# A change to a kernel

A Trainium2 kernel in raw Bass. Each change is traced through the code before it is run; then its result is given, and at the end why.

## The inputs

From the reference program:

~~~python
kernel_name = 'mk_lm_tower_d1_tok_ids1024_r4_e9320c'
~~~

The reference program's inputs, by name, type and shape:

~~~text
x: int32 [8, 1024]
L0_tok_embed: float32 [65536, 64]
L0_tok_proj_w: float32 [256, 64]
L0_tok_scale: float32 []
L0_attn_Wq_down: float32 [256, 1024]
L0_attn_Wk_down: float32 [256, 1024]
L0_attn_Wv_down: float32 [256, 1024]
L0_attn_Wq_up_c: float32 [64, 8]
L0_attn_Wq_up_e: float32 [64, 8]
L0_attn_Wk_up_c: float32 [64, 8]
L0_attn_Wk_up_e: float32 [64, 8]
L0_attn_Wv_up: float32 [64, 16]
L0_attn_Wc: float32 [256, 256]
L0_ffn_gate_w: float32 [8, 256]
L0_ffn_we_gate: float32 [8, 256, 256]
L0_ffn_we_up: float32 [8, 256, 256]
L0_ffn_we_down: float32 [8, 256, 256]
L0_ffn_ws_gate: float32 [512, 256]
L0_ffn_ws_up: float32 [512, 256]
L0_ffn_ws_down: float32 [256, 512]
~~~

## The kernel

This version passes the check below. Parts that the changes do not touch are left out, as marked.

~~~python
from contextlib import ExitStack
import numpy as np
import concourse.bass as bass
from concourse import mybir
ALU = mybir.AluOpType
ACT = mybir.ActivationFunctionType
AX = mybir.AxisListType
F32 = mybir.dt.float32
BF16 = mybir.dt.bfloat16
F32R = mybir.dt.float32r
I32 = mybir.dt.int32
U32 = mybir.dt.uint32
P = 128
BANK = 512
B, T, C = 8, 1024, 256
N = B * T
DIM = 64
H, DH, HALF = 16, 16, 8
LAT = 64
KT = C // P
TILES = T // P
ALLT = N // P
# ... lines 23 to 25 left out
UH = 4
# ... lines 27 to 31 left out
E, EI, TOPK = 8, 256, 2
CAP = 2560
SH = 512
CH = 512
QC = CAP // CH
# ... lines 37 to 39 left out
class Steps:
    def __init__(self, sem, names, free=1):
        self.sem, self.free, self.per = sem, free, len(names)
        self.at = {name: n + 1 for n, name in enumerate(names)}
# ... lines 44 to 49 stand in the diff
        return run * self.per + (self.per + self.free)
class Moves:
    def __init__(self, sem, per=1, free=1):
        self.sem, self.per, self.free = sem, per, free
    def by(self, run, n=None):
        return run * (16 * self.per) + 16 * (self.free + (self.per if n is None else n))
    def before(self, run):
        return self.by(run, 0)
def prepare(nc, io, keep):
    with ExitStack() as ctx:
        sb = lambda name, shape, dt=F32: ctx.enter_context(nc.sbuf_tensor(name, shape, dt))
        sem = lambda name: ctx.enter_context(nc.semaphore(name))
# ... lines 62 to 67 left out
        identf = sb("identf_p", [P, P])
        down_t = sb("down_t", [P, 3, H // 2, C])
        up = sb("up", [P, 3, 2, 3 * HALF])
        ps = ctx.enter_context(nc.psum_tensor("ps_prepare", [P, 8, BANK], F32))
# ... lines 72 to 77 left out
        def _(sp):
# ... lines 79 to 87 left out
        def _(dve):
# ... lines 89 to 127 left out
            for m in range(2):
                for half in range(2):
                    at = up[LAT * half:LAT * (half + 1), m, half]
                    ts(at[:, DH:DH + HALF:2], at[:, HALF + 1:DH:2], -1.0, None, ALU.mult).then_inc(up_rot, 1)
                    nc.vector.tensor_copy(at[:, DH + 1:DH + HALF:2], at[:, HALF:DH:2]).then_inc(up_rot, 1)
            for m in range(3):
                for ct in range(KT):
                    n = m * KT + ct
                    dve.wait_ge(eff_made, n + 1)
                    src = ps[:, 1 + n, 0:H * 3 * HALF].rearrange("p (h y d) -> p h y d", y=3, d=HALF)
                    if m < 2:
                        dst = keep["w_qk"][:, ct, m].rearrange("p y (d h) -> p h y d", d=HALF)
                        ts(dst, src, DH ** -0.5 if m == 0 else 1.0, None, ALU.mult)
                    else:
                        dst = keep["w_v"][:, ct].rearrange("p (h y d) -> p h y d", h=H, d=HALF)
                        nc.vector.tensor_copy(dst, src[:, :, 0:2, :])
        @block.tensor
        def _(pe):
# ... lines 146 to 168 left out
def alone(eng, sem, value, waited):
    eng.wait_ge(sem, value)
    if not isinstance(value, int):
        eng.sem_inc(waited, 1)
def at_first(x):
    return isinstance(x, int) and x == 0
def towers(nc, io, keep):
    with ExitStack() as ctx:
        sb = lambda name, shape, dt=F32: ctx.enter_context(nc.sbuf_tensor(name, shape, dt))
        sem = lambda name: ctx.enter_context(nc.semaphore(name))
        st = ctx.enter_context(nc.psum_tensor("st", [P, 4, BANK], F32))
        sm = ctx.enter_context(nc.psum_tensor("sm", [P, 3, BANK], F32))
        pv = ctx.enter_context(nc.psum_tensor("pv", [P, BANK], F32))
        identf, maskf = sb("identf", [P, P]), sb("maskf", [P, P])
        identb, maskb = sb("identb", [P, P], BF16), sb("maskb", [P, P], BF16)
        proj, scale = sb("proj", [P, C]), sb("scale", [P, 1])
        w_out, w_gate = sb("w_out", [P, KT, C]), sb("w_gate", [P, KT, E])
# ... lines 186 to 188 left out
        h = sb("h", [P, TILES, C])
        x2 = sb("x2", [P, TILES, C])
        stats, mv = sb("stats", [P, TILES, 6]), sb("mv", [P, TILES, 2])
        var, lnv, rstd, tmp = (sb(n, [P, TILES]) for n in ("var", "lnv", "rstd", "tmp"))
# ... lines 193 to 201 stand in the diff
        rot, rot_b = sb("rot", [P, BANK]), sb("rot_b", [P, BANK])
        v_next = sb("v_next", [P, TILES, H, DH])
        v = sb("v", [P, TILES, H * VW + DH])
        qa, ka = sb("qa", [P, UB, UH, T], BF16), sb("ka", [P, UB, UH, T], BF16)
        prob = sb("prob", [P, 4, 2, BANK])
        mx = sb("mx", [P, UH, len(MAX_BLOCKS)])
# ... lines 208 to 214 stand in the diff
        qk = [f"{a}{s}" for s in range(4) for a in ("c", "e", "r")]
        f_pe = Steps(sem("front_pe"), ["et0", "et1", "h0", "h1", "h2", "h3", "x0", "x1", "x2", "x3"] + qk
                     + [f"v{k}" for k in range(4)])
        f_act = Steps(sem("front_act"), ["et0", "et1", "h0", "h1", "h2", "h3", "ln", "rs", "x0", "x2"]
# ... lines 219 to 226 left out
        h_stored = Moves(sem("h_stored"))
# ... lines 228 to 238 left out
        a_mask = Steps(sem("masked"), [f"{2 * s + p}" for s in DIAG for p in range(2)])
        a_pv = Steps(sem("summed"), [f"{s}" for s in range(NS)], free=2)
        a_out = Steps(sem("sums_kept"), ["0", "1"])
        b_pe = Steps(sem("back_pe"), [f"yt{t}" for t in range(TILES)] + [f"z{n}" for n in range(4)]
                     + [f"w{k}" for k in range(4)] + [f"p{n}" for n in range(4)] + ["gate"])
# ... lines 244 to 252 stand in the diff
            if q < 2 and not at_first(b):
                return b_dve, b_act, b - 1, h, x2
# ... lines 255 to 257 left out
        def in_order(eng, front1, norm, front2, maxima, attend, between, back):
            front1(0)
            norm(f_dve, f_act, 0, hx, hx)
            front2(0)
            front1(1)
            norm(f_dve, f_act, 1, hx, hx)
            maxima()
            front2(1)
            def batch(b, left):
                for q in range(UB):
                    attend(UB * b + q, b, q, UB - 1 - q + UB * left)
                    if q == 1:
                        between(b - 1, None if at_first(b) else b - 1, b + 2 if left > 1 else None)
                back(b, left > 0)
                if left > 1:
                    front2(b + 2)
            batch(0, 2)
            with eng.Fori(1, B - 2) as b:
                batch(b, 2)
            batch(B - 2, 1)
            batch(B - 1, 0)
            norm(b_dve, b_act, B - 1, h, x2)
# ... lines 280 to 293 stand in the diff
                             ones[:].unsqueeze(1).to_broadcast([PARTS, UH * TILES, P])).then_inc(ones_loaded, 16)
            rows = lambda name, b: keep[name].rearrange("(b t p) c -> b p t c", p=P, t=TILES)[b]
            def front1(b):
                alone(sp, f_act.sem, f_act.by("h3", b), waited_sp)
                sp.dma_start(rows("h", b), hx[:]).then_inc(h_stored.sem, 16)
            def front2(b):
# ... lines 300 to 327 left out
            def attend(u, b, q, left):
# ... lines 329 to 341 left out
            def between(_, old, new):
                if old is not None:
                    alone(sp, b_dve.sem, b_dve.by("xn7", old), waited_sp)
                    sp.dma_start(rows("x2", old), x2[:]).then_inc(x2_stored.sem, 16)
                if new is not None:
                    front1(new)
                if old is not None:
# ... lines 349 to 368 stand in the diff
                pe.wait_ge(emb_loaded.sem, emb_loaded.by(b))
                for half in range(2):
                    for x in range(4):
                        ins = pe.transpose(st[:, half, P * x:P * (x + 1)], emb[:, 4 * half + x, :], identf[:])
# ... lines 373 to 385 left out
            def front1(b):
                if b:
                    pe.wait_ge(f_act.sem, f_act.end(b - 1))
                embed_turn(b)
                embed(b, None)
            def front2(b):
# ... lines 392 to 402 left out
                pe.wait_ge(f_act.sem, f_act.by("x2", b))
# ... lines 404 to 438 left out
                ins.then_inc(m_pe.sem, 1)
            def max_turn(u):
# ... lines 441 to 446 stand in the diff
                        if u and k == TURN_AT:
                            pe.wait_ge(m_dve.sem, m_dve.by(f"m{TURN_AT - 3}", u))
                            max_turn(0)
                        max_block(u, u, k)
            def attend(u, b, q, left):
# ... lines 452 to 536 left out
            def between(b, old, new):
# ... lines 538 to 554 left out
                if old is not None:
# ... lines 556 to 559 left out
                    for t in range(TILES):
                        for ct in range(KT):
                            ins = pe.matmul(st[:, 2, E * t:E * (t + 1)], yT[:, ct, P * t:P * (t + 1)], w_gate[:, ct],
                                            start=(ct == 0), stop=(ct == KT - 1))
                    ins.then_inc(b_pe.sem, 1)
            in_order(pe, front1, lambda *_: None, front2, maxima, attend, between, back)
# ... lines 566 to 572 stand in the diff
                for k in range(2):
                    act.wait_ge(f_pe.sem, f_pe.by(f"et{k}", b))
                    a(embT[:, BANK * k:BANK * (k + 1)], st[:, k, :], ACT.Copy).then_inc(f_act.sem, 1)
            def embed(b):
                for k, bank in enumerate((2, 3, 0, 1)):
                    act.wait_ge(f_pe.sem, f_pe.by(f"h{k}", b))
                    a(hx[:, 2 * k:2 * k + 2, :].rearrange("p t c -> p (t c)"), st[:, bank, :], ACT.Identity,
                      scale=scale[:, 0:1]).then_inc(f_act.sem, 1)
            def front1(b):
                embed_turn(b)
                embed(b)
            def front2(b):
# ... lines 585 to 607 left out
            def attend(u, b, q, left):
# ... lines 609 to 651 left out
        def _(pool):
# ... lines 653 to 655 left out
            def rows_of(b):
                if not at_first(b):
                    alone(pool, emb_loaded.sem, emb_loaded.before(b), waited_pool)
                nc.gpsimd.tensor_copy(row_of[:], keep["index"][:, bass.ds(b * TILES, TILES)]).then_inc(row_of_ready.sem, 1)
            def gather(b, tiles):
                alone(pool, row_of_ready.sem, row_of_ready.end(b), waited_pool)
                for t in tiles:
                    nc.gpsimd.indirect_dma_start(
# ... lines 664 to 670 stand in the diff
                gather(b, range(TILES))
            def front2(b):
# ... lines 673 to 681 left out
            def attend(u, b, q, left):
# ... lines 683 to 686 left out
                for s in range(NS):
                    c, j = STEPS[s]
                    if s in DIAG:
                        off = P * j - BANK * c
                        for p in range(2):
                            n = 2 * s + p
                            alone(pool, a_exp.sem, a_exp.by(str(n), u), waited_pool)
                            at = prob[:, n % 4, :, off:off + P]
                            nc.gpsimd.affine_select(out=at, in_=at, compare_op=ALU.is_ge, fill=0.0, base=0,
                                                    pattern=[[0, 2], [1, P]], channel_multiplier=-1).then_inc(a_mask.sem, 1)
# ... lines 697 to 703 stand in the diff
            nc.vector.memset(emb[:], 0.0).then_inc(const_made, 1)
            nc.vector.memset(ones[:], 1.0).then_inc(const_made, 1)
            nc.vector.memset(zero[:], 0.0).then_inc(const_made, 1)
            nc.vector.memset(v[:], 1.0).then_inc(const_made, 1)
# ... lines 708 to 714 stand in the diff
            def norm_stats(steps, run, src, tiles):
                for t in tiles:
                    nc.vector.bn_stats(stats[:, t, :], src[:, t, :]).then_inc(steps.sem, 1)
# ... lines 718 to 757 left out
            def front2(b):
# ... lines 759 to 797 left out
            def max_parts(u):
                dve.wait_ge(t_pe.sem, t_pe.by("t", u))
                dve.wait_ge(m_stored.sem, m_stored.before(u))
                turned = sm[0:UH * TILES, 1, 0:P]
# ... lines 802 to 816 left out
            def attend(u, b, q, left):
                beside = norm_beside(b, q, left)
                def norm_step(s):
                    if not beside:
                        return
                    steps, act_steps, run, src, out = beside
# ... lines 823 to 840 left out
                for s in range(NS):
                    if s * MAX_PER == TURN_AT and left:
                        max_parts(u + 1)
                    for k in range(MAX_PER * s, MAX_PER * (s + 1)):
                        if left >= 2:
# ... lines 846 to 851 stand in the diff
                    if t >= 2:
                        dve.wait_ge(b_dve.sem, b_dve.by(f"y{t - 2}", b))
                    nc.vector.reciprocal(rden[:, t % 2, :], src[:, :, DH]).then_inc(b_dve.sem, 1)
                    dve.wait_ge(b_dve.sem, b_dve.by(f"rc{t}", b))
# ... lines 856 to 863 left out
                for k in range(4):
                    dve.wait_ge(b_pe.sem, b_pe.by(f"w{k}", b))
                    at = h[:, 2 * k:2 * k + 2, :].rearrange("p t c -> p (t c)")
# ... lines 867 to 870 left out
            def between(_, old, new):
                if old is None:
                    return
                for n, bank in ((1, 3), (3, 1)):
                    half, ct = divmod(n, 2)
# ... lines 876 to 883 stand in the diff
RING = 7
RG = 2 * RING
FULL, REST = divmod(ALLT, RG)
AHEAD = 5
ITEMS = 2 * QC
MS, QT = SH // P, CH // P
SPLIT_AT = (5, 7)
SHARED = [f"{x}a{m}" for x in range(2) for m in range(MS)] + [f"{x}o{k}" for x in range(2) for k in range(2)]
assert all(RG * (i + 1) + AHEAD <= 2 * QT * (FIRST + i) for i in range(SECOND)) and FULL >= SECOND and REST > 0
def products(pe, out, w, x, contraction):
    for ct in range(contraction):
# ... lines 895 to 900 left out
def experts(nc, io, keep):
    with ExitStack() as ctx:
        sb = lambda name, shape, dt=F32: ctx.enter_context(nc.sbuf_tensor(name, shape, dt))
        sem = lambda name: ctx.enter_context(nc.semaphore(name))
        tr = ctx.enter_context(nc.psum_tensor("tr", [P, KT, BANK], F32))
        gu = ctx.enter_context(nc.psum_tensor("gu", [P, 4, BANK], F32))
        dn = ctx.enter_context(nc.psum_tensor("dn", [P, 2, BANK], F32))
        identf = sb("identf_e", [P, P])
# ... lines 909 to 922 left out
        we_h, we_l = sb("we_h", [P, 2, 2, KT, EI], F32R), sb("we_l", [P, 2, 2, KT, EI], F32R)
        xg = sb("xg", [P, 2, QT, C])
        xg_h, xg_l = sb("xg_h", [P, 2, KT, CH], F32R), sb("xg_l", [P, 2, KT, CH], F32R)
        e_sil, e_in = sb("e_sil", [P, 2, CH]), sb("e_in", [P, 2, KT, CH])
# ... lines 927 to 935 stand in the diff
        route_loaded, chain, shifted, exped, sel_ready, counted, routed = (sem(n) for n in (
            "route_loaded", "route_chain", "shifted_ready", "exp_ready", "sel_ready", "counts_ready", "routed"))
        s_pe = Steps(sem("shared_pe"), [f"{x}g{m}" for x in range(2) for m in range(MS)] + [f"{x}d{k}" for x in range(2) for k in range(2)])
        s_act = Steps(sem("shared_act"), [f"{x}s{m}" for x in range(2) for m in range(MS)])
        s_dve = Steps(sem("shared_dve"), SHARED)
        x_act = Steps(sem("shared_x_high"), ["0", "1"])
        x_dve = Steps(sem("shared_x_low"), ["0", "1"])
# ... lines 943 to 946 left out
        const_loaded, ws_loaded = sem("const_e_loaded"), sem("shared_weights_loaded")
        waited_sp, waited_pool = sem("waited_sp_e"), sem("waited_pool_e")
        idx_ready = Steps(sem("idx_ready"), ["copied"])
        row_loaded = [Moves(sem(f"row{k}_loaded"), RS // SRING) for k in range(SRING)]
        scattered = [Moves(sem(f"row{k}_scattered"), TOPK * RS // SRING, free=0) for k in range(SRING)]
        gathered = [Moves(sem(f"row{k}_gathered"), TOPK * RG // RING, free=0) for k in range(RING)]
        base_loaded = [Moves(sem(f"base{k}_loaded"), RG // RING) for k in range(RING)]
        out_stored = [Moves(sem(f"out{k}_stored"), RG // RING) for k in range(RING)]
# ... lines 955 to 966 stand in the diff
        wed_loaded = [Moves(sem(f"wed{x}_loaded")) for x in range(2)]
        we_split = Steps(sem("expert_weights_split"), [f"{a}{x}" for x in range(2) for a in ("high", "low")])
        tiles_of = lambda ap: ap.rearrange("(t p) c -> t p c", p=P)
# ... lines 970 to 979 stand in the diff
            with eng.Fori(0, SECOND - 1) as i:
                second_half(i, False)
            second_half(SECOND - 1, True)
        @block.sync
        def _(sp):
# ... lines 985 to 993 stand in the diff
            def load_weights(e, par):
                for n, src in enumerate((io["we_gate"], io["we_up"])):
                    sp.dma_start(we[:, par, n], src[e].rearrange("(k p) i -> p k i", p=P)).then_inc(we_loaded[par].sem, 16)
            def load_down(e, par):
                sp.dma_start(wed[:, par], io["we_down"][e].rearrange("(k p) i -> p k i", p=P)).then_inc(wed_loaded[par].sem, 16)
            def load_xs(run, x):
                sp.dma_start(xs[:, x], keep["x2T"].rearrange("p k (n t) -> n p k t", t=CH)[2 * run + x]).then_inc(xs_loaded[x].sem, 16)
            def load_hs(run, x):
# ... lines 1002 to 1007 stand in the diff
            for x in range(2):
                load_weights(x, x)
# ... lines 1010 to 1024 left out
                sp.dma_start(row[:, t % SRING], tiles_of(keep["x2"])[i * RS + t]).then_inc(row_loaded[t % SRING].sem, 16)
            def first_half(run, last):
# ... lines 1027 to 1033 left out
            def load_rows(r, x):
                sp.dma_start(xg[:, x % 2], queue_of(keep["queue"])[r * ITEMS + x]).then_inc(xg_loaded[x % 2].sem, 16)
            def expert_run(r, last):
                if not last:
                    for par in range(2):
# ... lines 1039 to 1045 stand in the diff
                        load_rows(r + 1, x + 2 - ITEMS)
                    alone(sp, e_act.sem, e_act.by(f"o{x}", r), waited_sp)
                    alone(sp, e_dve.sem, e_dve.by(f"o{x}", r), waited_sp)
                    sp.dma_start(queue_of(keep["expert_out"])[r * ITEMS + x], eo[:, x % 2]).then_inc(eo_stored[x % 2].sem, 16)
# ... lines 1050 to 1056 left out
            def second_half(i, last):
# ... lines 1058 to 1092 left out
        def _(pool):
# ... lines 1094 to 1137 left out
            for x in range(2):
                alone(pool, eo_stored[x].sem, eo_stored[x].before(E // 2), waited_pool)
            with pool.Fori(0, FULL) as i:
                gather(i, RG)
# ... lines 1142 to 1149 stand in the diff
            def shared(run):
                for x in range(2):
                    pe.wait_ge(x_act.sem, x_act.by(f"{x}", run))
                    pe.wait_ge(x_dve.sem, x_dve.by(f"{x}", run))
                    for m in range(MS):
                        n = x * MS + m
                        if n >= 2:
                            pe.wait_ge(s_dve.sem, s_dve.by(f"{(n - 2) // MS}a{(n - 2) % MS}", run))
                        else:
                            pe.wait_ge(s_dve.sem, s_dve.before(run))
                        for side in range(2):
                            ins = products(pe, gu[:, 2 * (n % 2) + side, :],
                                           lambda ct: [w[:, side, ct, P * m:P * (m + 1)] for w in (ws_h, ws_l)],
# ... lines 1163 to 1169 stand in the diff
                            ins.then_inc(counted, 1)
                for x in range(2):
                    for k in range(2):
                        if x or k == 0:
                            pe.wait_ge(s_dve.sem, s_dve.by(f"0o{k}" if x else f"0a{MS - 1}", run))
                        for q in range(2):
                            t = 2 * k + q
                            for ct in range(MS):
# ... lines 1178 to 1214 stand in the diff
                                                wed[:, par, ct], start=(ct == 0), stop=(ct == KT - 1))
                        ins.then_inc(e_pe.sem, 1)
            shared(0)
# ... lines 1218 to 1223 stand in the diff
            pe.wait_ge(e_act.sem, e_act.before(E // 2))
            pe.wait_ge(e_dve.sem, e_dve.before(E // 2))
            with pe.Fori(FIRST, FIRST + SECOND) as run:
                shared(run)
# ... lines 1228 to 1234 stand in the diff
                a(ws_h[:, n], ws[:, n], ACT.Copy).then_inc(ws_high, 1)
            def x_high(run, x):
                act.wait_ge(xs_loaded[x].sem, xs_loaded[x].by(run))
                a(xs_h[:, x], xs[:, x], ACT.Copy).then_inc(x_act.sem, 1)
            for x in range(2):
                x_high(0, x)
            def shared(run, more):
                for x in range(2):
                    for m in range(MS):
                        n = x * MS + m
                        act.wait_ge(s_pe.sem, s_pe.by(f"{x}g{m}", run))
                        if n >= 2:
                            act.wait_ge(s_dve.sem, s_dve.by(f"{(n - 2) // MS}a{(n - 2) % MS}", run))
                        a(sil[:, n % 2, :], gu[:, 2 * (n % 2), :], ACT.Silu).then_inc(s_act.sem, 1)
                        if at_first(run) and n == 1:
                            act.wait_ge(shifted, 1)
# ... lines 1251 to 1278 stand in the diff
                dve.wait_ge(ws_high, n + 1)
                tt(ws_l[:, n], ws[:, n], ws_h[:, n], ALU.subtract).then_inc(ws_low, 1)
            def x_low(run, x):
                dve.wait_ge(x_act.sem, x_act.by(f"{x}", run))
                tt(xs_l[:, x], xs[:, x], xs_h[:, x], ALU.subtract).then_inc(x_dve.sem, 1)
            for x in range(2):
                x_low(0, x)
            def shared(run, step, more):
                name = SHARED[step]
                x, k = int(name[0]), int(name[2:])
                if name[1] == "a":
                    dve.wait_ge(s_act.sem, s_act.by(f"{x}s{k}", run))
                    if step == 0:
                        dve.wait_ge(s_pe.sem, s_pe.before(run))
                    tt(inner[:, x, k, :], sil[:, step % 2, :], gu[:, 2 * (step % 2) + 1, :], ALU.mult).then_inc(s_dve.sem, 1)
                    if more and step in SPLIT_AT:
                        x_low(run + 1, SPLIT_AT.index(step))
                else:
                    if k == 0:
                        dve.wait_ge(hs_loaded[x].sem, hs_loaded[x].by(run))
                        dve.wait_ge(sum_stored[x].sem, sum_stored[x].before(run))
# ... lines 1300 to 1317 stand in the diff
            def weights(i, tiles):
                dve.wait_ge(combined.sem, combined.before(i))
                nc.vector.tensor_copy(w_now[:, 0:tiles], keep["weight"][:, bass.ds(i * RG, tiles), :]).then_inc(w_ready.sem, 1)
                dve.wait_ge(w_ready.sem, w_ready.by("copied", i))
# ... lines 1322 to 1349 left out
            def place_of(k):
                link(tt(rtmp, hot[k], pos, ALU.mult))
                link(red(pk[:, :, k], rtmp, AX.X, ALU.add))
                link(tt(rtmp, hot[k], start, ALU.mult))
                link(red(slot[:, :, k], rtmp, AX.X, ALU.add))
            def tiles_before(a, b, d):
                link(copy(b[:, 0:d, :], a[:, 0:d, :]))
# ... lines 1357 to 1363 stand in the diff
                elif step == 1:
                    first_of_equals(0)
                    link(ts(l2, hot0, MASKED, None, ALU.mult))
                    link(tt(l2, l2, lg, ALU.add))
# ... lines 1368 to 1411 left out
            def first_half(run):
# ... lines 1413 to 1416 left out
            def second_half(i, last):
                weights(i, RG)
                for step in range(len(SHARED)):
# ... lines 1420 to 1426 stand in the diff
                for t in range(tiles):
                    combine(i, t)
def tower_kernel(nc, io):
    dram = lambda name, shape, dt=F32: nc.dram_tensor(name, shape, dt).ap()
    with ExitStack() as ctx:
        sb = lambda name, shape, dt=F32: ctx.enter_context(nc.sbuf_tensor(name, shape, dt))
        keep = {
            "h": dram("h_rows", [N, C]), "h2": dram("h2_rows", [N, C]),
# ... lines 1435 to 1441 stand in the diff
            "scatter": sb("scatter_idx", [P, ALLT, TOPK], U32), "gather": sb("gather_idx", [P, ALLT, TOPK], U32),
            "weight": sb("weight", [P, ALLT, TOPK]),
        }
        prepare(nc, io, keep)
        towers(nc, io, keep)
        experts(nc, io, keep)
def constants():
# ... lines 1449 to 1453 left out
    at = np.arange(P)
    return {
        "cos": cols(np.cos(angle)), "sin": cols(np.sin(angle)),
# ... lines 1457 to 1464 stand in the diff
    before = np.concatenate([flat[:1], flat[:-1]])
    t = lambda x, *axes: np.ascontiguousarray(np.transpose(np.asarray(x), axes or None))
    side = lambda *x: np.ascontiguousarray(np.concatenate([np.asarray(v) for v in x], axis=1))
# ... lines 1468 to 1479 left out
def kernel(**inputs):
# ... lines 1481 to 1484 left out
    io = {k[3:]: nc.dram_tensor(k, v.shape, mybir.dt.from_np(v.dtype), kind="ExternalInput").ap() for k, v in arrays.items()}
    io["out"] = nc.dram_tensor("out", (N, C), F32, kind="ExternalOutput").ap()
# ... lines 1487 to 1489 left out
~~~

## The check

Each version is built for the chip and then run in the instruction-level simulator with its race detector on. The run must end, and the outputs must be finite and agree with the reference within bounds. A version can fail by a data race, a semaphore race, a deadlock, NaN or inf, wrong values, a read of memory that it has not written, or a refusal by the build. The simulator fills memory that was never written with NaN and refuses most reads of bytes that still belong to an earlier tile.

## Change 1, to the kernel above

~~~diff
--- before.py
+++ after.py
@@ -44,6 +44,8 @@
         assert len(self.at) == self.per
     def by(self, name, run=0):
         return run * self.per + (self.at[name] + self.free)
+    def last(self, name, run):
+        return run * self.per + (self.at[name] + self.free - self.per)
     def before(self, run):
         return run * self.per + self.free
     def end(self, run=0):
@@ -193,9 +195,8 @@
         big = sb("big", [P, 4, T])
         xnT = big[:, 2:4]
         yT_raw = big
-        small = sb("small", [P, TILES * C])
-        embT = small[:, 0:T]
-        y = small[:].rearrange("p (t c) -> p t c", c=C)
+        embT = sb("embT", [P, T])
+        y = x2
         yT = sb("yT", [P, KT, T])
         parts = sb("parts", [P, 2, 2, PARTS, BANK], BF16)
         res = sb("res", [P, 2, 2, BANK])
@@ -208,7 +209,6 @@
         nmax = sb("nmax", [P, UH, TILES])
         m_parts, m_res = sb("m_parts", [UH * TILES, PARTS, P], BF16), sb("m_res", [UH * TILES, P])
         rden = sb("rden", [P, 2, H])
-        lg_sb = sb("lg_sb", [P, TILES, E])
         row_of = sb("row_of", [P, TILES], U32)
         zero = sb("zero", [P, C])
         ones = sb("ones", [PARTS, P], BF16)
@@ -244,9 +244,10 @@
         b_act = Steps(sem("back_act"), ["z0", "z2", "ln", "rs", "p0", "p2"])
         b_dve = Steps(sem("back_dve"), [f"{a}{t}" for t in range(TILES) for a in ("rc", "y")] + ["z1", "z3"]
                       + [f"a{k}" for k in range(4)] + norm_steps + ["p1", "p3", "gate"])
-        h_loaded, h2_stored, x2_stored, x2T_stored, lg_stored = (Moves(sem(n)) for n in (
-            "h_loaded", "h2_stored", "x2_stored", "x2T_stored", "lg_stored"))
-        const_loaded, const_made, ones_loaded = sem("const_loaded"), sem("const_made"), sem("ones_loaded")
+        h_loaded, h2_stored, x2_stored, x2T_stored = (Moves(sem(n)) for n in (
+            "h_loaded", "h2_stored", "x2_stored", "x2T_stored"))
+        first_loaded, const_loaded, const_made, ones_loaded = (sem(n) for n in (
+            "first_loaded", "const_loaded", "const_made", "ones_loaded"))
         waited_sp, waited_pool, waited_dve, waited_pe = (sem(f"waited_{n}") for n in ("sp", "pool", "dve", "pe"))
         block = ctx.enter_context(nc.Block())
         def norm_beside(b, q, left):
@@ -280,14 +281,15 @@
             between(B - 1, B - 1, None)
         @block.sync
         def _(sp):
-            for dst, src in ((identf[:], io["identity"]), (maskf[:], io["mask"]), (proj[0:DIM, :], io["proj_t"]),
-                             (scale[:], io["scale"]), (w_out[:], io["w_out"].rearrange("(k p) c -> p k c", p=P)),
+            for dst, src in ((identf[:], io["identity"]), (proj[0:DIM, :], io["proj_t"]), (scale[:], io["scale"])):
+                sp.dma_start(dst, src).then_inc(first_loaded, 16)
+            for dst, src in ((maskf[:], io["mask"]), (w_out[:], io["w_out"].rearrange("(k p) c -> p k c", p=P)),
                              (w_gate[:], io["gate_t"].rearrange("(k p) e -> p k e", p=P)),
                              (cos[:], io["cos"]), (sin[:], io["sin"])):
                 sp.dma_start(dst, src).then_inc(const_loaded, 16)
             sp.wait_ge(const_made, 3)
             for m in (h_stored, *parts_stored, *aug_loaded, m_stored, m_loaded, zeroed,
-                      h_loaded, h2_stored, x2_stored, x2T_stored, lg_stored):
+                      h_loaded, h2_stored, x2_stored, x2T_stored):
                 sp.sem_inc(m.sem, 16)
             for q in range(UB):
                 sp.dma_start(ka[AUG:AUG + PARTS, q].rearrange("r h (n t) -> r (h n) t", t=P),
@@ -349,20 +351,18 @@
                     alone(sp, b_act.sem, b_act.by("p2", old), waited_sp)
                     alone(sp, b_dve.sem, b_dve.by("p3", old), waited_sp)
                     sp.dma_start(keep["x2T"].rearrange("p k (b t) -> b p k t", t=T)[old], yT[:]).then_inc(x2T_stored.sem, 16)
-                    alone(sp, b_dve.sem, b_dve.by("gate", old), waited_sp)
-                    sp.dma_start(keep["logits"][old], lg_sb[:]).then_inc(lg_stored.sem, 16)
             def back(b, more):
                 alone(sp, b_dve.sem, b_dve.by("a3", b), waited_sp)
                 sp.dma_start(rows("h2", b), h[:]).then_inc(h2_stored.sem, 16)
             nothing = lambda *_: None
             in_order(sp, front1, nothing, front2, maxima, attend, between, back)
-            for m in (h_stored, h2_stored, x2_stored, x2T_stored, lg_stored):
+            for m in (h_stored, h2_stored, x2_stored, x2T_stored):
                 alone(sp, m.sem, m.by(B - 1), waited_sp)
             alone(sp, zeroed.sem, zeroed.by(0), waited_sp)
         @block.tensor
         def _(pe):
-            pe.wait_ge(const_loaded, 16 * 8)
-            pe.wait_ge(const_made, 7)
+            pe.wait_ge(first_loaded, 16 * 3)
+            pe.wait_ge(const_made, 5)
             for steps in (f_pe, m_pe, t_pe, a_st, a_pv, b_pe):
                 pe.sem_inc(steps.sem, steps.free)
             def embed_turn(b):
@@ -441,6 +441,8 @@
                 alone(pe, t_dve.sem, t_dve.by("mn", u), waited_pe)
                 pe.transpose(sm[0:UH * TILES, 1, 0:P], nmax[:].rearrange("p h t -> p (h t)"), identf[:]).then_inc(t_pe.sem, 1)
             def maxima():
+                pe.wait_ge(const_loaded, 16 * 5)
+                pe.wait_ge(const_made, 7)
                 for u in range(2):
                     pe.wait_ge(aug_loaded[u].sem, aug_loaded[u].by(0))
                     for k in range(MAXES):
@@ -566,7 +568,7 @@
         @block.scalar
         def _(act):
             a = nc.scalar.activation
-            act.wait_ge(const_loaded, 16 * 8)
+            act.wait_ge(first_loaded, 16 * 3)
             for steps in (f_act, a_exp, a_out, b_act):
                 act.sem_inc(steps.sem, steps.free)
             def embed_turn(b):
@@ -664,7 +666,7 @@
                         out=emb[:, t, 0:DIM], out_offset=None, in_=io["embed"],
                         in_offset=bass.IndirectOffsetOnAxis(ap=row_of[:, t:t + 1], axis=0),
                     ).then_inc(emb_loaded.sem, 16)
-            def front1(b):
+            for b in range(2):
                 rows_of(b)
                 if b:
                     alone(pool, f_pe.sem, f_pe.by("et1", b - 1), waited_pool)
@@ -697,7 +699,7 @@
                     elif ahead and s == PLAIN[0]:
                         gather(b + 2, range(4 * q, 4 * q + 4))
             nothing = lambda *_: None
-            in_order(pool, front1, nothing, front2, nothing, attend, nothing, nothing)
+            in_order(pool, nothing, nothing, front2, nothing, attend, nothing, nothing)
         @block.vector
         def _(dve):
             ts, tt = nc.vector.tensor_scalar, nc.vector.tensor_tensor
@@ -708,7 +710,8 @@
             nc.vector.memset(proj[64:P, :], 0.0).then_inc(const_made, 1)
             for steps in (f_dve, m_dve, t_dve, b_dve, v_moved):
                 dve.sem_inc(steps.sem, steps.free)
-            dve.wait_ge(const_loaded, 16 * 8)
+            dve.wait_ge(first_loaded, 16 * 3)
+            dve.wait_ge(const_loaded, 16 * 5)
             nc.vector.tensor_copy(identb[:], identf[:]).then_inc(const_made, 1)
             nc.vector.tensor_copy(maskb[:], maskf[:]).then_inc(const_made, 1)
             dve.wait_ge(const_made, 7)
@@ -846,6 +849,7 @@
                             max_block(u + 2, k)
                     norm_step(s)
             def back(b, more):
+                dve.wait_ge(x2_stored.sem, x2_stored.before(b))
                 for t in range(TILES):
                     dve.wait_ge(b_pe.sem, b_pe.by(f"yt{t}", b))
                     src = st[:, t % 4, :].rearrange("p (h d) -> p h d", d=32)
@@ -876,8 +880,7 @@
                     dve.wait_ge(b_pe.sem, b_pe.by(f"p{n}", old))
                     nc.vector.tensor_copy(yT[:, ct, BANK * half:BANK * (half + 1)], st[:, bank, :]).then_inc(b_dve.sem, 1)
                 dve.wait_ge(b_pe.sem, b_pe.by("gate", old))
-                dve.wait_ge(lg_stored.sem, lg_stored.before(old))
-                nc.vector.tensor_copy(lg_sb[:].rearrange("p t e -> p (t e)"), st[:, 2, 0:TILES * E]).then_inc(b_dve.sem, 1)
+                nc.vector.tensor_copy(keep["logits"][:, bass.ds(old * (TILES * E), TILES * E)], st[:, 2, 0:TILES * E]).then_inc(b_dve.sem, 1)
             in_order(dve, lambda b: None, norm, front2, maxima, attend, between, back)
 FIRST, SECOND = 5, 3
 RS, SRING = ALLT // (FIRST - 1), 4
@@ -927,9 +930,11 @@
         eo = sb("eo", [P, 2, QT, C])
         places = [t[:, n].rearrange("p a b -> p (a b)")[:, half * BANK:(half + 1) * BANK].rearrange("p (t e) -> p t e", e=E)
                   for t in (xg, eo, e_in) for n in range(2) for half in range(2)]
-        lg, ex, eq, l2, sel, hot0, hot1, pre_a, pre_b, pos, rtmp, first = places
+        ex, eq, l2, sel, hot0, hot1, pre_a, pre_b, pos, rtmp = places[:10]
         hot = (hot0, hot1)
-        start = e_sil[:, 0].rearrange("p (t e) -> p t e", e=E)
+        lg = keep["logits"][:].rearrange("p (t e) -> p t e", e=E)
+        falling, starts = sb("falling", [P, E]), sb("starts", [P, E])
+        first, start = (t[:].unsqueeze(1).to_broadcast([P, ALLT, E]) for t in (falling, starts))
         best, total = sb("best", [P, ALLT]), sb("total", [P, ALLT])
         pk, kept, slot, gone, score = (sb(n, [P, ALLT, TOPK]) for n in ("pk", "kept", "slot", "gone", "score"))
         before, ones = sb("before", [P, P]), sb("ones_e", [P, P])
@@ -955,12 +960,14 @@
         w_ready = Steps(sem("w_ready"), ["copied"])
         half_sum = Steps(sem("half_sum"), [f"{t}" for t in range(RG)])
         combined = Steps(sem("combined"), [f"{t}" for t in range(RG)], free=RING)
-        e_pe = Steps(sem("expert_pe"), ["t0"] + [n for x in range(ITEMS) for n in (
-            [f"g{x}_0", f"g{x}_1"] + ([f"t{x + 1}"] if x < ITEMS - 1 else []) + [f"d{x}_0", f"d{x}_1"])])
-        e_act = Steps(sem("expert_act"), ["t0_0", "t0_1"] + [n for x in range(ITEMS) for n in (
-            [f"s{x}_0", f"s{x}_1"] + ([f"t{x + 1}_0", f"t{x + 1}_1"] if x < ITEMS - 1 else []) + [f"o{x}"])])
-        e_dve = Steps(sem("expert_dve"), ["t0_0", "t0_1"] + [n for x in range(ITEMS) for n in (
-            [f"a{x}_0", f"a{x}_1"] + ([f"t{x + 1}_0", f"t{x + 1}_1"] if x < ITEMS - 1 else []) + [f"o{x}"])])
+        e_pe = Steps(sem("expert_pe"), [n for x in range(ITEMS) for n in (
+            f"g{x}_0", f"g{x}_1", f"t{x + 1}", f"d{x}_0", f"d{x}_1")], free=3)
+        e_act = Steps(sem("expert_act"), [n for x in range(ITEMS) for n in (
+            f"s{x}_0", f"s{x}_1", f"t{x + 1}_0", f"t{x + 1}_1", f"o{x}")], free=3)
+        e_dve = Steps(sem("expert_dve"), [n for x in range(ITEMS) for n in (
+            f"a{x}_0", f"a{x}_1", f"t{x + 1}_0", f"t{x + 1}_1", f"o{x}")], free=3)
+        def turned(steps, x, r, part=""):
+            return steps.by(f"t{x}{part}", r) if x else steps.last(f"t{ITEMS}{part}", r)
         xg_loaded = [Moves(sem(f"xg{x}_loaded"), QC) for x in range(2)]
         eo_stored = [Moves(sem(f"eo{x}_stored"), QC) for x in range(2)]
         we_loaded = [Moves(sem(f"we{x}_loaded"), 2) for x in range(2)]
@@ -970,10 +977,11 @@
         chunk_of = lambda ap: ap.rearrange("(n t p) c -> n p t c", p=P, t=CH // P)
         queue_of = lambda ap: ap.rearrange("(n p t) c -> n p t c", p=P, t=CH // P)
         block = ctx.enter_context(nc.Block())
-        def in_order(eng, first_half, expert_run, second_half):
+        def in_order(eng, first_half, lead_in, expert_run, second_half):
             first_half(0)
             with eng.Fori(1, FIRST) as i:
                 first_half(i)
+            lead_in()
             with eng.Fori(0, E // 2 - 1) as r:
                 expert_run(r, False)
             expert_run(E // 2 - 1, True)
@@ -985,9 +993,6 @@
             for m in (*xs_loaded, *hs_loaded, *sum_stored, *row_loaded, *base_loaded,
                       *out_stored, *xg_loaded, *eo_stored, *we_loaded, *wed_loaded):
                 sp.sem_inc(m.sem, 16)
-            for dst, src in ((lg.rearrange("p (b t) e -> p b t e", t=TILES), keep["logits"].rearrange("b p t e -> p b t e")),
-                             (first, io["first"]), (start, io["start"]), (before[:], io["before"]), (ones[:], io["ones"])):
-                sp.dma_start(dst, src).then_inc(route_loaded, 16)
             for dst, src in ((ws[:, 0], io["ws_gate"].rearrange("(k p) i -> p k i", p=P)),
                              (ws[:, 1], io["ws_up"].rearrange("(k p) i -> p k i", p=P))):
                 sp.dma_start(dst, src).then_inc(ws_loaded, 16)
@@ -1002,6 +1007,9 @@
                 sp.dma_start(hs[:, x], chunk_of(keep["h2"])[2 * run + x]).then_inc(hs_loaded[x].sem, 16)
             for x in range(2):
                 load_xs(0, x)
+            for dst, src in ((falling[:], io["first"]), (starts[:], io["start"]), (before[:], io["before"]), (ones[:], io["ones"])):
+                sp.dma_start(dst, src).then_inc(route_loaded, 16)
+            for x in range(2):
                 load_hs(0, x)
             for dst, src in ((identf[:], io["identity"]), (wsd[:], io["ws_down"].rearrange("(k p) c -> p k c", p=P))):
                 sp.dma_start(dst, src).then_inc(const_loaded, 16)
@@ -1039,7 +1047,7 @@
                         alone(sp, we_split.sem, we_split.by(f"low{par}", r), waited_sp)
                         load_weights(2 * r + 2 + par, par)
                 for x in range(ITEMS):
-                    alone(sp, e_pe.sem, e_pe.by(f"t{x}", r), waited_sp)
+                    alone(sp, e_pe.sem, turned(e_pe, x, r), waited_sp)
                     if x + 2 < ITEMS:
                         load_rows(r, x + 2)
                     elif not last:
@@ -1142,8 +1150,7 @@
             gather(FULL, REST)
         @block.tensor
         def _(pe):
-            for steps in (s_pe, e_pe):
-                pe.sem_inc(steps.sem, steps.free)
+            pe.sem_inc(s_pe.sem, s_pe.free)
             pe.wait_ge(ws_high, 2)
             pe.wait_ge(ws_low, 2)
             pe.wait_ge(const_loaded, 16 * 2)
@@ -1163,7 +1170,7 @@
                                            lambda ct: (xs_h[:, x, ct, :], xs_l[:, x, ct, :]), KT)
                         ins.then_inc(s_pe.sem, 1)
                         if at_first(run) and n == 4:
-                            pe.wait_ge(route_loaded, 16 * 5)
+                            pe.wait_ge(route_loaded, 16 * 4)
                             pe.wait_ge(sel_ready, 1)
                             for k, w in enumerate((before, ones)):
                                 ins = pe.matmul(tr[:, k, :], w[:], sel.rearrange("p t e -> p (t e)"), start=True, stop=True)
@@ -1178,37 +1185,36 @@
                                 ins = pe.matmul(dn[:, k, C * q:C * (q + 1)], inner[:, x, ct, P * t:P * (t + 1)], wsd[:, ct],
                                                 start=(ct == 0), stop=(ct == MS - 1))
                         ins.then_inc(s_pe.sem, 1)
+            def turn(r, x):
+                pe.wait_ge(xg_loaded[x % 2].sem, xg_loaded[x % 2].by(r, x // 2 + 1))
+                if x:
+                    pe.wait_ge(e_dve.sem, turned(e_dve, x - 1, r, "_1"))
+                for ct in range(KT):
+                    for q in range(QT):
+                        ins = pe.transpose(tr[:, ct, P * q:P * (q + 1)], xg[:, x % 2, q, P * ct:P * (ct + 1)], identf[:])
+                ins.then_inc(e_pe.sem, 1)
             def expert_run(r, last):
-                def turn(x):
-                    pe.wait_ge(xg_loaded[x % 2].sem, xg_loaded[x % 2].by(r, x // 2 + 1))
-                    if x:
-                        pe.wait_ge(e_dve.sem, e_dve.by(f"t{x - 1}_1", r))
-                    for ct in range(KT):
-                        for q in range(QT):
-                            ins = pe.transpose(tr[:, ct, P * q:P * (q + 1)], xg[:, x % 2, q, P * ct:P * (ct + 1)], identf[:])
-                    ins.then_inc(e_pe.sem, 1)
-                pe.wait_ge(e_act.sem, e_act.before(r))
-                pe.wait_ge(e_dve.sem, e_dve.before(r))
-                turn(0)
                 for x in range(ITEMS):
                     par = x // QC
                     if x % QC == 0:
                         pe.wait_ge(we_split.sem, we_split.by(f"low{par}", r))
                         pe.wait_ge(wed_loaded[par].sem, wed_loaded[par].by(r))
-                    pe.wait_ge(e_act.sem, e_act.by(f"t{x}_1", r))
-                    pe.wait_ge(e_dve.sem, e_dve.by(f"t{x}_1", r))
+                    pe.wait_ge(e_act.sem, turned(e_act, x, r, "_1"))
+                    pe.wait_ge(e_dve.sem, turned(e_dve, x, r, "_1"))
                     for mt in range(KT):
                         for side in range(2):
                             ins = products(pe, gu[:, 2 * mt + side, :],
                                            lambda ct: [w[:, par, side, ct, P * mt:P * (mt + 1)] for w in (we_h, we_l)],
                                            lambda ct: (xg_h[:, x % 2, ct, :], xg_l[:, x % 2, ct, :]), KT)
                         ins.then_inc(e_pe.sem, 1)
-                    if x < ITEMS - 1:
-                        turn(x + 1)
+                    if x < ITEMS - 1 or not last:
+                        turn(r, x + 1)
+                    else:
+                        pe.sem_inc(e_pe.sem, 1)
                     pe.wait_ge(e_dve.sem, e_dve.by(f"a{x}_1", r))
                     for k in range(2):
-                        if x and k == 0:
-                            pe.wait_ge(e_act.sem, e_act.by(f"o{x - 1}", r))
+                        if k == 0:
+                            pe.wait_ge(e_act.sem, e_act.by(f"o{x - 1}", r) if x else e_act.before(r))
                         for q in range(2):
                             for ct in range(KT):
                                 ins = pe.matmul(dn[:, k, C * q:C * (q + 1)], e_in[:, x % 2, ct, P * (2 * k + q):P * (2 * k + q + 1)],
@@ -1218,6 +1224,8 @@
             with pe.Fori(1, FIRST) as i:
                 shared(i)
             pe.wait_ge(s_dve.sem, s_dve.before(FIRST))
+            turn(0, 0)
+            pe.sem_inc(e_pe.sem, e_pe.free - 1)
             with pe.Fori(0, E // 2 - 1) as r:
                 expert_run(r, False)
             expert_run(E // 2 - 1, True)
@@ -1228,7 +1236,7 @@
         @block.scalar
         def _(act):
             a = nc.scalar.activation
-            for steps in (s_act, x_act, e_act):
+            for steps in (s_act, x_act):
                 act.sem_inc(steps.sem, steps.free)
             act.wait_ge(ws_loaded, 16 * 2)
             for n in range(2):
@@ -1251,28 +1259,32 @@
                             a(ex, ex, ACT.Exp).then_inc(exped, 1)
                         if more and n in SPLIT_AT:
                             x_high(run + 1, SPLIT_AT.index(n))
+            def turn(r, x):
+                act.wait_ge(e_pe.sem, e_pe.by(f"t{x}", r) if x else 1)
+                for ct in range(KT):
+                    a(xg_h[:, x % 2, ct, :], tr[:, ct, :], ACT.Copy).then_inc(e_act.sem, 1)
             def expert_run(r, last):
-                def turn(x):
-                    act.wait_ge(e_pe.sem, e_pe.by(f"t{x}", r))
-                    for ct in range(KT):
-                        a(xg_h[:, x % 2, ct, :], tr[:, ct, :], ACT.Copy).then_inc(e_act.sem, 1)
-                turn(0)
                 for x in range(ITEMS):
                     for mt in range(KT):
                         act.wait_ge(e_pe.sem, e_pe.by(f"g{x}_{mt}", r))
                         if x:
                             act.wait_ge(e_dve.sem, e_dve.by(f"a{x - 1}_{mt}", r))
                         a(e_sil[:, mt, :], gu[:, 2 * mt, :], ACT.Silu).then_inc(e_act.sem, 1)
-                    if x < ITEMS - 1:
-                        turn(x + 1)
+                    if x < ITEMS - 1 or not last:
+                        turn(r, x + 1)
+                    else:
+                        act.sem_inc(e_act.sem, 2)
                     act.wait_ge(e_pe.sem, e_pe.by(f"d{x}_0", r))
                     act.wait_ge(eo_stored[x % 2].sem, eo_stored[x % 2].by(r, x // 2))
                     a(eo[:, x % 2, 0:2].rearrange("p t c -> p (t c)"), dn[:, 0, :], ACT.Copy).then_inc(e_act.sem, 1)
-            in_order(act, lambda i: shared(i, True), expert_run, lambda i, last: shared(i + FIRST, not last))
+            def lead_in():
+                turn(0, 0)
+                act.sem_inc(e_act.sem, e_act.free - 2)
+            in_order(act, lambda i: shared(i, True), lead_in, expert_run, lambda i, last: shared(i + FIRST, not last))
         @block.vector
         def _(dve):
             tt, stt = nc.vector.tensor_tensor, nc.vector.scalar_tensor_tensor
-            for steps in (s_dve, x_dve, e_dve, w_ready, half_sum, combined):
+            for steps in (s_dve, x_dve, w_ready, half_sum, combined):
                 dve.sem_inc(steps.sem, steps.free)
             for n in range(2):
                 dve.wait_ge(ws_loaded, 16 * 2)
@@ -1300,18 +1312,19 @@
                     dve.wait_ge(s_pe.sem, s_pe.by(f"{x}d{k}", run))
                     tt(out_s[:, x, 2 * k:2 * k + 2].rearrange("p t c -> p (t c)"), dn[:, k, :],
                        hs[:, x, 2 * k:2 * k + 2].rearrange("p t c -> p (t c)"), ALU.add).then_inc(s_dve.sem, 1)
+            def turn(r, x):
+                for ct in range(KT):
+                    dve.wait_ge(e_act.sem, e_act.by(f"t{x}_{ct}", r) if x else ct + 1)
+                    tt(xg_l[:, x % 2, ct, :], tr[:, ct, :], xg_h[:, x % 2, ct, :], ALU.subtract).then_inc(e_dve.sem, 1)
             def expert_run(r, last):
-                def turn(x):
-                    for ct in range(KT):
-                        dve.wait_ge(e_act.sem, e_act.by(f"t{x}_{ct}", r))
-                        tt(xg_l[:, x % 2, ct, :], tr[:, ct, :], xg_h[:, x % 2, ct, :], ALU.subtract).then_inc(e_dve.sem, 1)
-                turn(0)
                 for x in range(ITEMS):
                     for mt in range(KT):
                         dve.wait_ge(e_act.sem, e_act.by(f"s{x}_{mt}", r))
                         tt(e_in[:, x % 2, mt, :], e_sil[:, mt, :], gu[:, 2 * mt + 1, :], ALU.mult).then_inc(e_dve.sem, 1)
-                    if x < ITEMS - 1:
-                        turn(x + 1)
+                    if x < ITEMS - 1 or not last:
+                        turn(r, x + 1)
+                    else:
+                        dve.sem_inc(e_dve.sem, 2)
                     dve.wait_ge(e_pe.sem, e_pe.by(f"d{x}_1", r))
                     dve.wait_ge(eo_stored[x % 2].sem, eo_stored[x % 2].by(r, x // 2))
                     nc.vector.tensor_copy(eo[:, x % 2, 2:4].rearrange("p t c -> p (t c)"), dn[:, 1, :]).then_inc(e_dve.sem, 1)
@@ -1357,7 +1370,7 @@
                 link(tt(b[:, d:, :], a[:, d:, :], a[:, :ALLT - d, :], ALU.add))
             def route(step):
                 if step == 0:
-                    dve.wait_ge(route_loaded, 16 * 5)
+                    dve.wait_ge(route_loaded, 16 * 4)
                     highest(lg)
                     tt(ex, lg, wide(best[:]), ALU.subtract).then_inc(shifted, 1)
                     dve.wait_ge(shifted, 1)
@@ -1420,7 +1433,10 @@
                     for t in beside(step, RG):
                         combine(i, t)
                     shared(i + FIRST, step, not last)
-            in_order(dve, first_half, expert_run, second_half)
+            def lead_in():
+                turn(0, 0)
+                dve.sem_inc(e_dve.sem, e_dve.free - 2)
+            in_order(dve, first_half, lead_in, expert_run, second_half)
             for i in range(SECOND, FULL + 1):
                 tiles = RG if i < FULL else REST
                 weights(i, tiles)
@@ -1435,7 +1451,7 @@
             "x2": dram("x2_rows", [N, C]), "x2T": dram("x2_cols", [P, KT, N]),
             "parts": dram("qk_parts", [B, 2, PARTS, 2, P, T], BF16),
             "max": dram("max_parts", [UNITS, PARTS, UH * TILES, P], BF16),
-            "logits": dram("logits", [B, P, TILES, E]), "queue": dram("queues", [E * CAP, C]),
+            "logits": sb("logits", [P, ALLT * E]), "queue": dram("queues", [E * CAP, C]),
             "expert_out": dram("expert_out", [E * CAP, C]), "sum": dram("shared_sum", [N, C]),
             "index": sb("index", [P, ALLT], U32),
             "w_qk": sb("w_qk", [P, KT, 2, 3, P]), "w_v": sb("w_v", [P, KT, C]),
@@ -1457,8 +1473,8 @@
         "identity": np.eye(P, dtype=f),
         "mask": np.where(at[None, :] > at[:, None], MASKED, 0.0).astype(f),
         "before": (at[:, None] < at[None, :]).astype(f), "ones": np.ones((P, P), f),
-        "first": np.ascontiguousarray(np.broadcast_to(np.arange(E, 0, -1, dtype=f), (P, ALLT, E))),
-        "start": np.ascontiguousarray(np.broadcast_to(np.arange(E, dtype=f) * CAP, (P, ALLT, E))),
+        "first": np.ascontiguousarray(np.broadcast_to(np.arange(E, 0, -1, dtype=f), (P, E))),
+        "start": np.ascontiguousarray(np.broadcast_to(np.arange(E, dtype=f) * CAP, (P, E))),
     }
 def layouts(a):
     flat = np.asarray(a["x"]).reshape(-1)
~~~

### Trace

1. The diff in order.
- `Steps.last`: value of a name in the previous run.
- `small` removed; `embT` becomes its own [P, T]; `y = x2`.
- `lg_sb` and `lg_stored` removed; constants split into `first_loaded` (3 DMAs) and `const_loaded` (5).
- PE waits 3 and `const_made` 5, with the rest moved to `maxima`; ACT waits `first_loaded`; DVE waits both.
- Pool: both first gathers run before `in_order`.
- DVE `back` waits `x2_stored`; the gate copy goes to `keep["logits"]` in SBUF.
- Experts: `places[:10]`, broadcast `first` and `start`, `route_loaded` of 4.
- `e_pe`, `e_act`, `e_dve` are re-stepped with `free=3`; `turn` becomes cyclic, with `lead_in` and trailing `sem_inc`s.

2. `y = x2`. Can `back(b)` overwrite x2 of batch b-1 too early? Its store is awaited by `x2_stored.before(b)` = 16b+16: 16 at b=0 from SP's initial increment, 32 at b=1 after one store. PE's reads of x2 precede `p3`. DVE waits p1, p3 and gate in `between`, earlier in its own order. The reverse direction: x2 is written by the norm of b in a later `attend`. By then DVE has waited `w3` in `back(b)`, which PE issues after its z transposes, and matmuls complete in program order. Both shapes are [P, 8, 256]. Ordered.

3. `embT`: ACT writes it on et0 and et1 of run b. ACT waited h3 of run b-1, after PE's last read. This closes.

4. Constants. First group: identf, proj, scale = 3. Second: maskf, w_out, w_gate, cos, sin = 5. `const_made`: emb, ones, zero, v, proj = 5, then identb and maskb = 7. PE's `front1(0)` needs identf, emb and proj, all covered. PE's `front2(0)` precedes `maxima`, so could it read something unwaited? It depends on normalised data from DVE, and DVE passes both DMA waits and `const_made` 7 before its first norm. Covered transitively.

5. Pool. `b=0` gathers; `b=1` waits `emb_loaded.before(1)`, then et1 of run 0, and PE needs only gather 0 to reach et1. Run 1's increments begin after PE has passed its run-0 wait. No cycle is printed; Pool's `front2` body is left out.

6. Logits. The tensor is [P, 512]; batch b takes columns 64b to 64b+63, the same as "p (t e)" with t global. It has one PSUM input and fp32 SBUF output, legal on DVE. Its readers are in the next block. `lg_stored` goes together with its wait and final wait. SBUF falls in the towers (8 KiB and 256 B removed, 4 KiB and 2 KiB added) and grows about 2.1 KiB in the experts, whose total cannot be formed.

7. Routing scratch. `sel` moves from `eo` to the second half of xg slot 1. Item rows can reach xg only after scatter, which follows the slots that routing computes, so PE's read of `sel` is finished. `falling` and `starts` are [P, 8] and match their new inputs; the stride-0 broadcast is a legal read. Four DMAs are posted and both printed waits say `16 * 4`.

8. Caller arity of `in_order`: ACT and DVE pass `lead_in`. SP's `first_half(run, last)` takes two arguments, so it does not fit that helper. SP's call site is left out.

9. Step numbers. ITEMS = 10 and per = 50. In `e_pe`, t10 is position 3 of item 9, so 48. `last("t10", 0)` = 48 + 3 - 50 = 1. In `e_act`, t10_0 = 48 and t10_1 = 49 give 1 and 2. After `lead_in` each semaphore is meant to stand at 3 = `before(0)`. For r=1, x=0: `last` = 51 and is the t10 of run 0. `turn(r, 10)` waits `xg_loaded[0].by(r, 6)` = 80r + 112, the first load of the next run. After run 3 the total is 203 = `before(4)`, as waited. The totals balance.

10. Which increment supplies each value? On PE: `turn(0, 0)` ends with `ins.then_inc(e_pe.sem, 1)` and the next line is `pe.sem_inc(e_pe.sem, e_pe.free - 1)`, an increment of 2. ACT waits `1` before reading `tr`, and SP waits `turned(e_pe, 0, 0)` = 1 before it overwrites xg[:, 0]. Nothing stands between the last transpose and the `sem_inc`. The Trainium skill's PSUM page states that semaphore operations are executed by the sequencer, which waits only for prior instructions to be dispatched, not completed. So e_pe can go 0 to 2 while eight transposes are still running, and then to 3. The wait for 1 can be met by either increment.

11. Does another line hold the `sem_inc` back? Before this change PE did `pe.sem_inc(steps.sem, steps.free)` at its very start, before any engine instruction on that semaphore. Now e_pe has no initial value and no wait follows the transposes. ACT's `turn(0, 0)` has only the e_pe wait; no e_dve wait or other completion condition covers `tr`. The question stays open against the kernel.

12. The same pattern on ACT: two copies with `then_inc`, then `act.sem_inc(e_act.sem, 1)`. DVE waits `ct + 1` = 1 and 2 before reading `xg_h`. The sequencer increment can supply the 1, or with the first copy the 2. On DVE: two subtracts, then `dve.sem_inc(e_dve.sem, 1)`, and PE waits `turned(e_dve, 0, 0, "_1")` = 2. It can pass with `xg_l` half written.

13. Last run, x = 9: PE posts g9_0 and g9_1, then `pe.sem_inc(e_pe.sem, 1)`. ACT's wait for g9_0 needs one of these and g9_1 needs two, so the early 1 can stand in for a product. ACT's `act.sem_inc(e_act.sem, 2)` after the two Silus can likewise stand in for s9_0 and s9_1. `dve.sem_inc(e_dve.sem, 2)` after the products can stand in for a9_1, which PE awaits before reading `e_in`.

14. Middle trips use no bare increment: g, t and d are all attached to engine instructions. The `dn` reuse wait at x=0 is `e_act.before(r)`, the previous o9, and e_dve a0_1 follows the previous o9 on DVE. `gu` reuse waits t_1, which follows a9_1. These are sound.

15. Weighing. The towers' changes close. In the experts the arithmetic balances, but bare sequencer increments share a semaphore with in-flight engine increments, and waits lie between their values. The first met is e_pe ≥ 1 in the lead-in. Its consequence would be early reads of `tr` (a data race), but the defect itself is a wait that different increments can meet. If the simulator ordered `sem_inc` after engine completion, it would pass. The forecast is a semaphore race.

Verdict before the run: it fails with a semaphore race (chance of passing: 30 in 100).

### Result

The version failed with a semaphore race.

~~~text
SemaphoreRace: SP (I-13543) waits for semaphore $206 expert_pe >= 1, which can be met by PE (I-14973) (incremented it to 1) and also by PE (I-14974) (incremented it to 3): on hardware the wait may pass after either.
~~~

## Trying a fix

Steps 10, 12 and 13 found this. SP's wait for `expert_pe` >= 1 should count the transpose's increment, I-14973; I-14974 is the bare `e_pe.free - 1`, raising 1 to 3. All six new bare increments need their engine first to await its own latest counted increment.

~~~diff
--- before.py
+++ after.py
@@ -1211,4 +1211,5 @@
                         turn(r, x + 1)
                     else:
+                        pe.wait_ge(e_pe.sem, e_pe.by(f"g{x}_1", r))
                         pe.sem_inc(e_pe.sem, 1)
                     pe.wait_ge(e_dve.sem, e_dve.by(f"a{x}_1", r))
@@ -1226,4 +1227,5 @@
             pe.wait_ge(s_dve.sem, s_dve.before(FIRST))
             turn(0, 0)
+            pe.wait_ge(e_pe.sem, 1)
             pe.sem_inc(e_pe.sem, e_pe.free - 1)
             with pe.Fori(0, E // 2 - 1) as r:
@@ -1274,4 +1276,5 @@
                         turn(r, x + 1)
                     else:
+                        act.wait_ge(e_act.sem, e_act.by(f"s{x}_1", r))
                         act.sem_inc(e_act.sem, 2)
                     act.wait_ge(e_pe.sem, e_pe.by(f"d{x}_0", r))
@@ -1280,4 +1283,5 @@
             def lead_in():
                 turn(0, 0)
+                act.wait_ge(e_act.sem, 2)
                 act.sem_inc(e_act.sem, e_act.free - 2)
             in_order(act, lambda i: shared(i, True), lead_in, expert_run, lambda i, last: shared(i + FIRST, not last))
@@ -1325,4 +1329,5 @@
                         turn(r, x + 1)
                     else:
+                        dve.wait_ge(e_dve.sem, e_dve.by(f"a{x}_1", r))
                         dve.sem_inc(e_dve.sem, 2)
                     dve.wait_ge(e_pe.sem, e_pe.by(f"d{x}_1", r))
@@ -1436,4 +1441,5 @@
             def lead_in():
                 turn(0, 0)
+                dve.wait_ge(e_dve.sem, 2)
                 dve.sem_inc(e_dve.sem, e_dve.free - 2)
             in_order(dve, first_half, lead_in, expert_run, second_half)
~~~

Each bare increment now follows the increments that earlier waits count, so it can no longer stand in for them. Lead-in waits are 1, 2 and 2; in the last run they are 200 on all three semaphores. Totals stay at 203, and each new wait needs only work already issued, so no cycle arises. No space is added. The remaining risk is a second fault, hidden so far, in the cyclic turns, the shared scratch or left-out lines. Chance of passing: 77 in 100.

The patched version passed the check.

The pass confirms that the reported race is gone and that no fault hid behind it. The patched version was not run on a chip. It is a cure: the cyclic turns, step counts and totals stay. No overlap is given up, since each engine's next instruction there already depends on the work now awaited. The message reported one site, the PE lead-in; no run tested the other five hunks alone. The try said that all six increments need a wait on the engine's own count; that is one sufficient form. In the last run, for example, PE's `pe.sem_inc(e_pe.sem, 1)` would also be ordered if it stood below `pe.wait_ge(e_dve.sem, e_dve.by(f"a{x}_1", r))`, because that product comes after g9_1 has completed.

## Why change 1 failed

The deciding rule is on the Trainium skill's PSUM page: the sequencer executes a semaphore operation once earlier engine instructions are dispatched, not completed. A later bare increment is therefore not ordered by its place in the code. It is safe when it is ordered after the wait that does not count it, or after the completions which that wait counts; here it was ordered after neither. A chip would be exposed too (not run). Before the change `steps.free` was added ahead of any engine increment of these semaphores, and no bare increment came later.

The trace in hindsight. Step 10 decided it, and steps 12 and 13 hold for the same reason. Step 9's values recount correctly: 48, 1, 51, 203 and 80r + 112. The result settles step 15's condition: the simulator does not order `sem_inc` after engine completion. The sites in steps 12 and 13 were not reported, and the patched version has a wait at each. Steps 5 and 8 touched left-out lines (Pool's `front2`, SP's call site) and step 6 could not form the space total; the patched version's pass shows that none of these blocks the check.

To carry over. When a change moves or adds a bare `sem_inc` after engine instructions that increment the same semaphore, look for any wait on a value that either could supply. Then look for what orders the bare increment after that wait or after the completions it counts; a wait on the engine's own count between the two is one such thing.
